# A change to a kernel

A Trainium2 kernel in raw Bass. Each change is traced through the code before it is run; then its result is given, and at the end why.

## The inputs

From the reference program:

~~~python
kernel_name = 'mk_gnn_resnorm_d1_gnn_r8_2c994b'
~~~

The reference program's inputs, by name, type and shape:

~~~text
x: float32 [6250, 64]
src: int32 [206250]
dst: int32 [206250]
edge_attr_64: float32 [206250, 64]
L0_gnn_u: float32 [1, 16]
L0_gnn_W1a: float32 [128, 128]
L0_gnn_b1a: float32 [128]
L0_gnn_W1b: float32 [64, 128]
L0_gnn_b1b: float32 [64]
L0_gnn_W2a: float32 [128, 128]
L0_gnn_b2a: float32 [128]
L0_gnn_W2b: float32 [64, 128]
L0_gnn_b2b: float32 [64]
L0_gnn_Wr: float32 [64, 128]
L0_gnn_br: float32 [64]
~~~

## The kernel

This version passes the check below. Parts that the changes do not touch are left out, as marked.

~~~python
import numpy as np
import concourse.bass as bass
from concourse import mybir
from contextlib import ExitStack
N = 6250
E = 206250
D = 64
H = 128
GE = 512
NQ = 403
NT = 4 * NQ
NBK = 13
BQ = 31
BG = 2 * BQ
NC = 49
CL = NC + 1
R = 3
KC = 120
PART = 65
ROW = R * 3 * PART + 1
RUN = 14
CAP = 128 * RUN
# ... lines 23 to 30 left out
WIN = 64
PB = 13
LEAD = 44
FIRST = -LEAD // 2
# ... lines 35 to 41 stand in the diff
TABLES = BQ * (NBK - 1) - 2
TAILS = TABLES + 4
BIG = 1024.0
MAGIC = 12582912.0
EPS = 1e-5
# ... lines 47 to 53 stand in the diff
HALF = RUN * R // 2
def program(nc, xt, dstr, srcc, dstc, ea, wpk, cst, pos3, out):
    f32, bf16, i32, i16 = mybir.dt.float32, mybir.dt.bfloat16, mybir.dt.int32, mybir.dt.int16
    ALU, ACT, AX = mybir.AluOpType, mybir.ActivationFunctionType, mybir.AxisListType
    region = nc.dram_tensor("region", [ROWS, ROW // 2], i32, kind="Internal").ap()
# ... lines 59 to 62 left out
    with ctx:
        def sb(name, shape, dt=f32):
            return ctx.enter_context(nc.sbuf_tensor(name, shape, dt))
        def pb(name, n):
            return ctx.enter_context(nc.psum_tensor(name, [128, n], f32))
        def sem(name):
            return ctx.enter_context(nc.semaphore(name))
        W = sb("W", [128, W_ALL])
        C = sb("C", [128, C_ALL])
        ident = C[:, C_ID:C_ID + 128]
        pos_of = sb("pos_of", [128, R, 128], i16)
        trib = sb("trib", [128, 128], bf16)
        oneb = sb("oneb", [128, 128], bf16)
# ... lines 76 to 82 stand in the diff
        Wc = sb("Wc", [128, D])
        WRX = sb("WRX", [65, D])
        G = sb("G", [64, D])
        di = sb("di", [128, 4, GE], i32)
        base = sb("base", [128, 4])
        wf = sb("wf", [128, 4])
        wb = sb("wb", [128, 4], i32)
# ... lines 90 to 92 left out
        spi = sb("spi", [1, 4], i32)
        state = sb("state", [1, 8])
        trip = sb("trip", [1, 2], i32)
        baseB = sb("baseB", [128, NQ])
        sc = sb("sc", [128, NT], i32)
# ... lines 98 to 123 stand in the diff
        Dz = sb("Dz", [128, 2, 3, BG])
        S = sb("S", [128, 4, 2, 128], bf16)
        dsum = sb("dsum", [KC, 2, 8])
        dest = sb("dest", [KC, 8 * NDC], i32)
        ntot = sb("ntot", [NC, 1])
# ... lines 129 to 142 left out
        Z = sb("Z", [128, 2, 3, 8, PART])
        Zb = Z[:, :, :, :, :].bitcast(bf16)
        Dzb = Dz[:, :, :, :].bitcast(bf16)
        M = sb("M", [128, 2, 4, R, 128], bf16)
# ... lines 147 to 152 left out
        OH = sb("OH", [128, 2, RUN, R, 128], bf16)
# ... lines 154 to 173 left out
        gw = gbuf[:, :, :].bitcast(i32)
        zero = gw[:, 2, 2048:2048 + ROW // 2]
        HH = pb("HH", 512)
        MS = pb("MS", 512)
        CK = pb("CK", 512)
# ... lines 179 to 185 stand in the diff
            return 128 if b < 3 else NQ - 384
        def quads_of(c):
            return min(CQ, NQ - CQ * c)
        def bank4(n):
            return (PA, PBk)[n // 2 % 2][:, 512 * (n % 2):512 * (n % 2) + 512]
        (p_c, p_w, p_sc, p_f, p_g, p_v, p_k, p_t, p_s, p_P, p_pz, p_pt) = [sem(f"p{i}") for i in range(12)]
        p_xt = [sem(f"p_xt{k}") for k in range(4)]
        p_di = [sem(f"p_di{b}") for b in range(4)]
        def ptiles(n):
            return min(4, NC - 4 * n)
        with nc.Block() as block:
            @block.sync
            def _(e):
                e.dma_start(C[:, :], cst).then_inc(p_c, 16)
# ... lines 200 to 210 left out
            def _(e):
# ... lines 212 to 218 left out
                def fold(k, o, i):
                    e.wait_ge(p_f, k)
                    e.activation(o, i, ACT.Copy).then_inc(p_g, 1)
                fold(1, WRX[0:64, :], HH[0:64, 0:D])
                fold(2, G[:, :], MS[0:64, 0:D])
                for n in range(PB):
                    w = 128 * ptiles(n)
                    e.wait_ge(p_P, n + 1)
                    e.activation(pz(n)[:, 0:w], bank4(n)[:, 0:w], ACT.Copy).then_inc(p_pz, 1)
                fold(4, Wc[:, :], HH[:, 0:D])
                fold(5, WRX[64:65, :], MS[64:65, 0:D])
                e.wait_ge(p_k, 16)
            @block.gpsimd
            def _(e):
                e.memset(Z[:, :, :, :, :], 0.0).then_inc(p_t, 1)
# ... lines 234 to 240 stand in the diff
                e.memset(Dz[:, :, :, :], 0.0)
                e.memset(BS[:, :, :, :, :], 0.0)
                e.memset(ind[:, :], 0.0).then_inc(p_t, 1)
                e.wait_ge(p_t, 2)
                e.memset(ind[:, 62:63], 1.0)
                e.memset(Z[:, :, 1, :, 64:65], 1.0).then_inc(p_t, 1)
            @block.vector
            def _(e):
                turn = [0]
                def then(ins):
                    turn[0] += 1
                    ins.then_inc(p_v, 1)
                    e.wait_ge(p_v, turn[0])
# ... lines 254 to 264 stand in the diff
                for b in range(4):
                    n = rowsof(b)
                    e.wait_ge(p_di[b], 16)
                    e.tensor_reduce(base[0:n, b:b + 1], di[0:n, b, :], AX.X, ALU.min)
                    then(e.tensor_reduce(big[0:n, b:b + 1], di[0:n, b, :], AX.X, ALU.max))
                    e.tensor_tensor(span[0:n, b:b + 1], big[0:n, b:b + 1], base[0:n, b:b + 1], ALU.subtract)
                e.wait_ge(p_w, 16)
                e.tensor_copy(pw[0:64, :, :], W[0:64, None, W_E:W_E + H].to_broadcast([64, 4, H]))
# ... lines 273 to 282 left out
            def _(e):
# ... lines 284 to 287 left out
                e.matmul(HH[:, 0:D], C[0:64, C_ID2:C_ID2 + 2 * D], mid, start=False, stop=True).then_inc(p_f, 1)
                e.matmul(MS[0:64, 0:D], W[0:64, W_RZ:W_RZ + D], mid, start=True, stop=True).then_inc(p_f, 1)
                for n in range(PB):
# ... lines 291 to 294 left out
                    for t in range(ptiles(n)):
                        last = e.matmul(bank4(n)[:, 128 * t:128 * t + 128],
                                        xta[:, 512 * n + 128 * t:512 * n + 128 * t + 128],
                                        W[0:65, W_XA:W_XA + H], start=True, stop=True)
                    last.then_inc(p_P, 1)
                    if n == 8:
                        e.wait_ge(p_s, 1)
                        e.matmul(RK[0:1, 0:128], span[:, 4:5], ident, start=True, stop=True).then_inc(p_f, 1)
# ... lines 303 to 305 left out
                e.matmul(MS[64:65, 0:D], W[0:64, W_BR:W_BR + 1], mid, start=False, stop=True).then_inc(p_f, 1)
        trips = nc.alloc_registers("trips", engines=mybir.ALL_ENGINES)
        nc.regs_mov(trips, 1)
        s_ch = [sem(f"s_ch{i}") for i in range(NB)]
        s_pw = [sem(f"s_pw{i}") for i in range(4)]
        s_sc = [sem(f"s_sc{i}") for i in range(NS)]
        s_gb = [sem(f"s_gb{i}") for i in range(3)]
        s_kw = [sem(f"s_kw{i}") for i in range(4)]
        s_nx = [sem(f"s_nx{i}") for i in range(2)]
# ... lines 315 to 327 stand in the diff
        def block_at(i, lag):
            return (i + lag) // BQ if (i + lag) % BQ == 0 and 0 <= (i + lag) // BQ < NBK else None
        def pe_ranks(i):
# ... lines 331 to 337 stand in the diff
        pe_count = {2 * FIRST - 1: 0}
        for i in range(2 * FIRST, 2 * NP + 4):
            pe_count[i] = pe_count[i - 1] + pe_ranks(i)
        def of_pair(m):
            return min(2, NQ - 2 * m)
# ... lines 343 to 348 left out
        with nc.Fori(0, trips) as _k:
            with nc.Block() as block:
                @block.sync
                def _(e):
# ... lines 353 to 366 left out
                    def load_window(q):
# ... lines 368 to 370 left out
                        e.dma_start(pw[64:128, q % 4, :], ptab[bass.ds(w, WIN), :]).then_inc(s_pw[q % 4], 16)
# ... lines 372 to 404 left out
                def _(e):
# ... lines 406 to 430 left out
                    def permute(q, h, beside=None):
                        P = (PA, PBk)[h]
# ... lines 433 to 437 left out
                        for j in range(R):
                            for t in range(2):
                                last = e.matmul(P[:, 256 * j:256 * j + 3 * PART].rearrange("p (k f) -> p k f", k=3),
# ... lines 441 to 443 left out
                                if (j, t) == (R - 1, 1):
                                    last.then_inc((s_pA, s_pB)[h], 1)
                                if beside is not None and (j, t) in ((0, 1), (2, 0)):
                                    message(beside, 2 * h + j // 2)
                    def rank(i, beside=None):
                        if not pe_ranks(i):
                            for j in range(4 if beside is not None else 0):
                                message(beside, j)
                            return
                        if 0 <= i + 4 < NQ:
# ... lines 454 to 469 stand in the diff
                            e.wait_ge(s_tab, 5)
                        if i == TABLES + 3:
                            e.wait_ge(s_tab, 12)
                        last = None
                        if beside is not None:
                            message(beside, 0)
                        q = i + 42
                        if 0 <= q < NQ:
                            e.wait_ge(s_oc, q // 2 + 1)
                            k = q % BQ
                            last = e.matmul(CK[:, 0:4 * CL], ind[:, 30 - k:158 - k],
                                            OC[:, q % OCN, :, :].rearrange("p t c -> p (t c)"),
                                            start=k == 0, stop=k == BQ - 1)
                        if beside is not None:
# ... lines 484 to 507 stand in the diff
                            e.matmul(RK[:, 0:4 * CL], trib[:, :], OC[:, q % OCN, :, :].rearrange("p t c -> p (t c)"),
                                     start=True, stop=False)
                        if beside is not None:
                            message(beside, 2)
                        if 0 <= q < NQ:
                            last = e.matmul(RK[:, 0:4 * CL], sel[:, k:k + 1].to_broadcast([128, 128]),
                                            BS[:, b % 2, :, :, :].rearrange("p g t c -> p (g t c)"),
# ... lines 515 to 518 left out
                        if 0 <= q < NQ:
                            b = q // BQ
                            e.wait_ge(s_S, q // 2 + 1)
                            for g in range(2):
                                k = 2 * (q % BQ) + g
                                at_g = Q_DEST + 3 * ((2 * q + g) % 8)
                                last = e.matmul(RK[:, at_g:at_g + 3], S[:, q % 4, g, :],
                                                Dzb[:, b % 2, :, 2 * k + 1], start=True, stop=True)
                        if i == TABLES + 1:
                            e.wait_ge(s_tab, 2)
# ... lines 529 to 535 stand in the diff
                            last = e.matmul(RK[:, Q_MORE:Q_MORE + 1], C[0:1, C_ONES:C_ONES + 128], state[0:1, 2:3],
                                            start=True, stop=True)
                        last.then_inc(s_rk, 1)
# ... lines 539 to 557 left out
                    def gather_sum(c):
# ... lines 559 to 562 left out
                        for k in range(RUN):
                            if k % TR == 0:
                                e.wait_ge(s_OHv, 2 * c + k // TR + 1)
                            for j in range(R):
                                last = e.matmul(o, OH[:, c % 2, k, j, :],
                                                gb[:, c % 3, ROW * k + 3 * PART * j:ROW * k + 3 * PART * (j + 1)],
                                                start=k == 0 and j == 0, stop=k == RUN - 1 and j == R - 1)
                        last.then_inc(s_acc, 1)
                    def turn(n):
# ... lines 572 to 574 left out
                        for k in range(in_batch(n)):
                            last = e.transpose(PBk[0:64, 512 * (n % 2) + 128 * k:512 * (n % 2) + 128 * k + 128],
                                               NTb[:, n % 2, k, :], ident)
                        last.then_inc(s_tx, 1)
                    def first(n):
# ... lines 580 to 586 left out
                    def second(n):
# ... lines 588 to 591 left out
                        for k in range(in_batch(n)):
# ... lines 593 to 595 left out
                            last = e.matmul(o, xo[:, n % 2, p], WRX[:, :], start=False, stop=True)
                        last.then_inc(s_y, 1)
# ... lines 598 to 600 left out
                    e.wait_ge(s_r, NP)
                    e.wait_ge(s_tail, 2 * NDC)
# ... lines 603 to 611 left out
                    for n in range((NC - 1 - 6) // 4, NBAT):
                        if n > (NC - 1 - 6) // 4:
                            turn(n)
                        if n > (NC - 1 - 7) // 4:
                            first(n)
# ... lines 617 to 619 left out
                def _(e):
                    def relu(q):
                        e.wait_ge(s_h, q + 1)
# ... lines 623 to 638 stand in the diff
                        if g >= NS:
                            e.wait_ge(s_sc[g % NS], 16 * (g // NS))
                        if g == 0:
                            for b in range(4):
                                e.wait_ge(s_kw[b], 16)
                        P = (PA, PBk)[h]
                        e.activation(stb[:, g % NS, 0:9 * PART].rearrange("p (j f) -> p j f", j=R),
                                     P[0:KC, 0:768].rearrange("p (j f) -> p j f", j=R)[:, :, 0:3 * PART],
                                     ACT.Copy).then_inc((s_eA, s_eB)[h], 1)
# ... lines 648 to 658 stand in the diff
                        if 0 <= m < NP:
                            copy_x(m)
                    def copy_zt(n):
# ... lines 662 to 665 left out
                        e.activation(ZT[0:64, n % 2, 0:w], PBk[0:64, 512 * (n % 2):512 * (n % 2) + w],
                                     ACT.Copy).then_inc(s_zt, 1)
# ... lines 668 to 686 left out
                    def ids(c):
# ... lines 688 to 692 left out
                        e.activation(ids2[:, c % 2, :, :].rearrange("p (k j) u -> p k j u", j=R),
                                     of.to_broadcast([128, RUN, R, 2]), ACT.Copy).then_inc(s_id, 1)
# ... lines 695 to 702 left out
                def _(e):
                    links = [0]
                    def link(ins):
                        links[0] += 1
                        ins.then_inc(s_ch1, 1)
                    def after_link():
                        e.wait_ge(s_ch1, links[0])
                    def windows(b):
                        n = rowsof(b)
                        e.tensor_scalar(wb[0:n, b:b + 1], base[0:n, b:b + 1], float(NX - WIN), None, ALU.min)
                        e.tensor_scalar(wf[0:n, b:b + 1], base[0:n, b:b + 1], float(NX - WIN), None, ALU.min).then_inc(s_sw, 1)
                        e.tensor_scalar(diag[0:n, b, 0:n], C[0:n, C_ID:C_ID + n], base[0:n, b:b + 1], None,
                                        ALU.mult).then_inc(s_dg, 1)
                    def keys(b):
                        n = rowsof(b)
                        e.wait_ge(s_sw, b + 1)
                        e.tensor_scalar(keyb[0:n, b, :], di[0:n, b, :], wf[0:n, b:b + 1], None, ALU.subtract).then_inc(s_key, 1)
# ... lines 720 to 726 stand in the diff
                                        baseB[:, BQ * b:BQ * b + BQ, None].to_broadcast([128, BQ, 4]),
# ... lines 728 to 745 stand in the diff
                        e.tensor_tensor(OC[:, q % OCN:q % OCN + of_pair(m), :, :].rearrange(
                                            "p q t (c u) -> p (q t) c u", u=2),
                                        clsb[:, :].rearrange("p (c u) -> p c u", u=2)[:, None, :, :].to_broadcast(
                                            [128, n, CL // 2, 2]),
                                        cls[:, k:k + n, None, :].to_broadcast([128, n, CL // 2, 2]),
                                        ALU.is_equal).then_inc(s_oc, 1)
# ... lines 752 to 756 left out
                    def rest(m):
                        n = 4 * of_pair(m)
                        e.wait_ge(s_x, m + 1)
                        e.tensor_tensor(Z[:, m % 2, 1, 0:n, 0:D],
                                        MS[:, 0:n * D].rearrange("p (j f) -> p j f", f=D),
                                        Zb[:, m % 2, 0, 0:n, 1:2 * D:2], ALU.subtract).then_inc(s_r, 1)
                    def low(m):
                        n = 4 * of_pair(m)
                        e.wait_ge(s_r, m + 1)
                        e.tensor_tensor(Zb[:, m % 2, 2, 0:n, 1:2 * D:2], Z[:, m % 2, 1, 0:n, 0:D],
                                        Zb[:, m % 2, 1, 0:n, 1:2 * D:2], ALU.subtract).then_inc(s_l, 1)
                    def places(q, h):
                        if h == 0:
                            e.wait_ge(s_dst, q + 1)
                            if q >= 2:
                                e.wait_ge(s_pB, q - 1)
                        for t in (2 * h, 2 * h + 1):
                            last = e.tensor_scalar(M[:, q % 2, t, :, :], pos_of[:, :, :], pos[:, q % 16, t:t + 1], None,
                                                   ALU.is_equal)
                        if h:
                            last.then_inc(s_M, 1)
# ... lines 778 to 824 stand in the diff
                        link(e.tensor_tensor(Dz[0:CL, b % 2, 1, :], Dz[0:CL, b % 2, 0, :], Dzb[0:CL, b % 2, 0, 1::2],
                                             ALU.subtract))
                        after_link()
                        link(e.tensor_tensor(Dzb[0:CL, b % 2, 2, 1::2], Dz[0:CL, b % 2, 1, :], Dzb[0:CL, b % 2, 1, 1::2],
                                             ALU.subtract))
                    def stair(m):
                        q, n = 2 * m, 2 * of_pair(m)
                        e.wait_ge(s_ch1, LINKS * ((q + of_pair(m) - 1) // BQ) + LINKS)
                        if q >= 4:
                            e.wait_ge(s_rk, pe_count[q - 3 - 4])
                        k = 2 * (q % (2 * BQ))
                        e.tensor_tensor(S[0:CL, q % 4:q % 4 + of_pair(m), :, 0:KC].rearrange(
# ... lines 837 to 840 left out
                                        ALU.is_ge).then_inc(s_S, 1)
                    def destinations(q):
                        c = q // 4
                        n = 2 * min(4, NQ - 4 * c)
                        e.tensor_reduce(dsum[:, c % 2, 0:n], RK[0:KC, Q_DEST:Q_DEST + 3 * n].rearrange("p (g k) -> p g k", k=3),
                                        AX.X, ALU.add).then_inc(s_tail, 1)
                        e.wait_ge(s_tail, 2 * c + 1)
# ... lines 848 to 854 stand in the diff
                    def tables():
                        e.tensor_scalar(vrow[:, :], RK[:, Q_OFF:Q_OFF + NC], col(C_14P), None, ALU.is_gt).then_inc(s_tab, 1)
                        e.tensor_reduce(state[0:1, 1:2], RK[0:1, Q_OFT:Q_OFT + NC], AX.X, ALU.max).then_inc(s_tab, 1)
                        e.tensor_copy(ntwo[:, :], RK[0:TP, Q_MORE + 1:Q_MORE + 2]).then_inc(s_tab, 1)
                        e.wait_ge(s_tab, 5)
                        e.tensor_scalar(over[:, :], ntwo[:, :], float(CAP), float(OVER), ALU.is_ge, ALU.mult)
                        e.tensor_tensor(wrow[:, :], vrow[:, :], C[:, C_ROWX:C_ROWX + NC], ALU.mult).then_inc(s_tab, 1)
                        e.wait_ge(s_tab, 6)
                        e.tensor_scalar(idx2[:, :], wrow[:, :], float(ZROW), None, ALU.add).then_inc(s_tab, 1)
                        e.tensor_scalar(state[0:1, 2:3], state[0:1, 1:2], float(CAP), None, ALU.is_gt).then_inc(s_tab, 1)
                        e.wait_ge(s_tab, 8)
                        e.scalar_tensor_tensor(state[0:1, 3:4], state[0:1, 2:3], -1.0, state[0:1, 0:1], ALU.add,
                                               ALU.add).then_inc(s_tab, 1)
                        e.wait_ge(s_tab, 9)
                        e.tensor_copy(state[0:1, 0:1], state[0:1, 3:4])
                        e.scalar_tensor_tensor(state[0:1, 5:6], state[0:1, 3:4], 0.0, state[0:1, 4:5], ALU.is_gt,
                                               ALU.add).then_inc(s_tab, 1)
                        e.wait_ge(s_tab, 10)
                        e.tensor_copy(state[0:1, 4:5], state[0:1, 5:6])
                        e.tensor_copy(trip[0:1, 0:1], state[0:1, 5:6])
                        e.scalar_tensor_tensor(tidx[:, :], C[0:TP, C_TAIL:C_TAIL + TR], ntwo[:, 0:1],
                                               over[:, 0:1].to_broadcast([TP, TR]), ALU.add, ALU.add).then_inc(s_tab, 1)
                    def next_pass():
                        e.tensor_copy(moreB[:, :], RK[:, Q_MORE:Q_MORE + 1]).then_inc(s_tab, 1)
                        e.wait_ge(s_tab, 12)
                        e.tensor_scalar(step64[:, :], moreB[:, :], -float(WIN), float(WIN), ALU.mult, ALU.add).then_inc(s_tab, 1)
                        e.tensor_scalar(kt1[:, 0:1], qs[:, :], float(CAP), moreB[0:CL, :], ALU.add,
                                        ALU.mult).then_inc(s_tab, 1)
# ... lines 883 to 889 stand in the diff
                        e.wait_ge(s_rk, pe_count[i])
                        if 0 <= i + 5 < NQ:
# ... lines 892 to 899 stand in the diff
                            chain_places(block_at(i, 10))
                        if block_at(i, 7) is not None:
                            chain_steps(block_at(i, 7))
# ... lines 903 to 908 left out
                    for b in range(4):
                        keys(b)
                    e.wait_ge(s_bb, 4)
# ... lines 912 to 924 stand in the diff
                        if 0 <= m + 3 < NP:
                            stair(m + 3)
                        if 0 <= 2 * m - 1 < NQ:
                            places(2 * m - 1, 0)
                            places(2 * m - 1, 1)
# ... lines 930 to 940 stand in the diff
                        e.wait_ge(s_id, c + 1)
                        if c >= 2:
                            e.wait_ge(s_acc, c - 1)
                        for h in range(2):
                            e.tensor_tensor(
                                OH[:, c % 2, TR * h:TR * h + TR, :, :].rearrange("p k j (n u) -> p (k j) n u", u=2),
                                lane2[:, None, :, :].to_broadcast([128, HALF, 64, 2]),
                                ids2[:, c % 2, HALF * h:HALF * h + HALF, None, :].to_broadcast([128, HALF, 64, 2]),
                                ALU.is_equal).then_inc(s_OHv, 1)
                    def add(p):
# ... lines 951 to 954 left out
                        e.tensor_tensor(t[:, :, 0:D], t[:, :, 0:D], a[:, 0:n, 0:D], ALU.add).then_inc(s_ad, 1)
                        e.wait_ge(s_ad, 3 * p + 1)
                        e.tensor_tensor(t, t, a[:, 0:n, PART:2 * PART], ALU.add).then_inc(s_ad, 1)
                        e.wait_ge(s_ad, 3 * p + 2)
                        e.tensor_tensor(t, t, a[:, 0:n, 2 * PART:3 * PART], ALU.add).then_inc(s_ad, 1)
                    def mean(n):
# ... lines 961 to 964 left out
                        e.tensor_tensor(bt[:, 0:k, :], W[:, None, W_BB:W_BB + D].to_broadcast([128, k, D]),
                                        t[:, :, D:D + 1].to_broadcast([128, k, D]), ALU.mult).then_inc(s_sw, 1)
# ... lines 967 to 969 left out
                        e.tensor_tensor(ut[:, 0:k, :], bt[:, 0:k, :], t[:, :, 0:D], ALU.add).then_inc(s_sw, 1)
# ... lines 971 to 973 left out
                        e.tensor_tensor(NTb[:, n % 2, 0:k, :], ut[:, 0:k, :],
                                        cnt[:, n % 2, 3, 0:k, None].to_broadcast([128, k, D]), ALU.mult).then_inc(s_nt, 1)
                    def variance(n):
# ... lines 977 to 980 left out
                        e.tensor_reduce(cnt[:, n % 2, 1, 0:k], sq[:, n % 2, 0:k, :], AX.X, ALU.add).then_inc(s_var, 1)
                    def finish(n):
# ... lines 983 to 988 left out
                        e.tensor_tensor(ob[:, n % 3, 0:k, :], (MS, RK)[n % 2][:, 0:D * k].rearrange("p (k f) -> p k f", f=D),
                                        cnt[:, n % 2, 0, 0:k, None].to_broadcast([128, k, D]), ALU.mult).then_inc(s_fin, 1)
# ... lines 991 to 1008 left out
                def _(e):
                    e.memset(zero, 0).then_inc(s_zz, 1)
                    for g in range(2 * NQ):
                        q, h = g // 2, g % 2
                        e.wait_ge((s_eA, s_eB)[h], q + 1)
                        if h == 0 and q % 4 == 0:
                            e.wait_ge(s_tail, 2 * (q // 4) + 2)
# ... lines 1016 to 1018 left out
                        if h == 1 and 0 <= r < TR:
                            if r == 0:
                                e.wait_ge(s_tab, 11)
# ... lines 1022 to 1040 left out
def constants():
# ... lines 1042 to 1045 left out
    c[0:64, C_ID2:C_ID2 + 64] = c[0:64, C_ID2 + 64:C_ID2 + 128] = np.eye(64)
    c[:, C_CLS:C_CLS + CL] = 128.0 * np.arange(CL)
    c[:, C_IOTA:C_IOTA + KC] = np.arange(KC)
    c[:, C_ROT:C_ROT + BG] = 128.0 * (np.arange(BG) % NROT)
    c[0:CL, C_DIFF:C_DIFF + CL] = np.eye(CL) - np.eye(CL, k=1)
    c[:, C_ROWX:C_ROWX + NC] = (STRIDE // RUN) * np.arange(NC)[None, :] + p[:, None] + MARGIN // RUN - ZROW
    c[:, C_TRI:C_TRI + 128] = np.triu(np.ones((128, 128)), 1) + BIG * np.eye(128)
# ... lines 1053 to 1065 stand in the diff
    c[:, C_EPS] = EPS
    return c
def places():
# ... lines 1069 to 1106 left out
~~~

## The check

Each version is built for the chip and then run in the instruction-level simulator with its race detector on. The run must end, and the outputs must be finite and agree with the reference within bounds. A version can fail by a data race, a semaphore race, a deadlock, NaN or inf, wrong values, a read of memory that it has not written, or a refusal by the build. The simulator fills memory that was never written with NaN and refuses most reads of bytes that still belong to an earlier tile. The race detector takes semaphore waits and drains, with what follows from them, as order. Queue order serves between TensorE's matmuls and transposes, except in the row-tile case below; on another engine it does not order a compute instruction's write after an earlier compute instruction's read, whatever the distance. It also counts as data races, when nothing orders them, two engines on one PSUM bank and 32-partition quadrant, reads included; two matmuls from different row tiles of one tiling mode into one bank and quadrant; and two Pool instructions in which different Q7 cores both read or both write the same 16 partitions, the cores being counted from each operand's start partition. A wait on an engine's compute instruction covers its earlier compute instructions. Most reads of SBUF or PSUM bytes last written under another tensor's name are refused, padding included.

## Change 1, to the kernel above

~~~diff
--- before.py
+++ after.py
@@ -35,7 +35,9 @@
 OCN = 40
 NB = 3
 CQ = 2
-LINKS = 20
+PARTS = 5
+LINKS = 11
+COPIES = 3
 NP = -(-NQ // 2)
 NDC = -(-NQ // 4)
 NS = 8
@@ -47,7 +49,7 @@
 TW = 65
 W_E, W_XA, W_1B, W_2O, W_2B, W_RZ, W_RX, W_B2A, W_B2B, W_BR, W_BB, W_ALL = (
     0, 128, 256, 320, 448, 576, 640, 768, 769, 770, 771, 835)
-C_ID, C_MID, C_ID2, C_CLS, C_IOTA, C_ROT, C_DIFF, C_ROWX, C_TRI, C_TRI50, C_SEL, C_LANE, C_ONES, C_P64, C_KT, C_14P, C_DC, C_MASK, C_TAIL, C_EPS, C_TWO, C_ALL = (
+C_ID, C_MID, C_ID2, C_CLS, C_IOTA, C_ROT, C_DIFF, C_ROWX, C_TRI, C_TRI50, C_SEL, C_LANE, C_ONES, C_P64, C_KT, C_14P, C_DC, C_NEVER, C_TAIL, C_EPS, C_TWO, C_ALL = (
     0, 128, 192, 320, 370, 490, 552, 602, 651, 779, 829, 891, 1019, 1147, 1148, 1149, 1150, 1151, 1152, 1166, 1168, 1266)
 TR = RUN // 2
 TP = 2 * NC
@@ -76,7 +78,8 @@
         tri50 = sb("tri50", [CL, CL], bf16)
         sel = sb("sel", [128, BQ], bf16)
         ind = sb("ind", [128, 192], bf16)
-        idb = sb("idb", [64, BQ], bf16)
+        rotb = sb("rotb", [1, BG], bf16)
+        tri51 = sb("tri51", [CL, CL], bf16)
         clsb = sb("clsb", [128, CL], bf16)
         iotab = sb("iotab", [CL, KC], bf16)
         laneb = sb("laneb", [128, 128], bf16)
@@ -98,26 +101,19 @@
         dc = sb("dc", [128, NT], i32)
         lid = sb("lid", [128, 4 * 4 * BQ])
         cls = sb("cls", [128, 2 * 4 * BQ, 2], bf16)
-        kd = sb("kd", [128, 4 * BQ])
-        off_lo = sb("off_lo", [128, 4 * BQ])
-        off_any = sb("off_any", [128, 4 * BQ])
+        kd = sb("kd", [128, 4 * BQ], i32)
+        off_any = sb("off_any", [128, 4 * BQ], i32)
         hi = sb("hi", [128, 4 * BQ], i32)
         OC = sb("OC", [128, OCN, 4, CL], bf16)
         pos = sb("pos", [128, 16, 4])
         kt1 = sb("kt1", [CL, BG])
-        kt2 = sb("kt2", [CL, BG])
-        kc = sb("kc", [CL, BG])
         kcb = sb("kcb", [CL, BG], bf16)
         oneg = sb("oneg", [CL, BG])
-        run_in = sb("run_in", [CL, BG])
+        run_in = sb("run_in", [CL, 2, BG])
         at = sb("at", [CL, BG])
-        inside = sb("inside", [CL, BG])
-        end = sb("end", [CL, BG])
-        use = sb("use", [CL, BG])
-        dd = sb("dd", [CL, 4, BG])
-        carry = sb("carry", [CL, 2])
+        dd = sb("dd", [CL, 3, BG])
+        carry = sb("carry", [CL, 1])
         qs = sb("qs", [CL, 1])
-        offs = sb("offs", [CL, 2, BG])
         offs2 = sb("offs2", [CL, 2 * BG, 2], bf16)
         cntS = sb("cntS", [64, 4, CL], bf16)
         BS = sb("BS", [128, 2, 2, 2, CL], bf16)
@@ -179,7 +175,7 @@
         PA = pb("PA", 1024)
         PBk = pb("PBk", 1024)
         RK = pb("RK", 512)
-        Q_OFT, Q_OFF, Q_DEST, Q_MORE = 200, 400, 464, 490
+        Q_OFT, Q_OFI, Q_OFF, Q_DEST, Q_MORE = 200, 300, 400, 464, 490
         def col(c, p=128):
             return C[0:p, c:c + 1]
         def rowsof(b):
@@ -234,7 +230,6 @@
                 e.memset(T[:, :, :], 0.0)
                 e.memset(stg[:, :, :], 0.0)
                 e.memset(oneg[:, :], 1.0)
-                e.memset(carry[:, :], 0.0)
                 e.memset(qs[:, :], 0.0)
                 e.memset(state[:, :], 1.0)
                 e.memset(S[:, :, :, :], 0.0)
@@ -254,11 +249,15 @@
                 e.memset(span[:, :], 0.0)
                 then(e.memset(base[:, :], 0.0))
                 e.memset(oneb[:, :], 1.0)
+                e.memset(cntS[32:64, 1::2, :], 0.0)
+                e.memset(cntS[32:64, 0::2, :], 1.0)
                 e.wait_ge(p_c, 16)
                 e.tensor_copy(trib[:, :], C[:, C_TRI:C_TRI + 128])
                 e.tensor_copy(tri50[:, :], C[0:CL, C_TRI50:C_TRI50 + CL])
                 e.tensor_copy(sel[:, :], C[:, C_SEL:C_SEL + BQ])
-                e.tensor_copy(idb[32:32 + BQ, :], C[32:32 + BQ, C_ID + 32:C_ID + 32 + BQ])
+                e.tensor_copy(rotb[:, :], C[0:1, C_ROT:C_ROT + BG])
+                e.tensor_copy(carry[:, :], C[0:CL, C_NEVER:C_NEVER + 1])
+                e.tensor_tensor(tri51[:, :], C[0:CL, C_TRI50:C_TRI50 + CL], C[0:CL, C_ID:C_ID + CL], ALU.add)
                 e.tensor_copy(clsb[:, :], C[:, C_CLS:C_CLS + CL])
                 e.tensor_copy(iotab[:, :], C[0:CL, C_IOTA:C_IOTA + KC])
                 e.tensor_copy(laneb[:, :], C[:, C_LANE:C_LANE + 128])
@@ -315,13 +314,13 @@
         s_ob = [sem(f"s_ob{i}") for i in range(3)]
         s_xo = [sem(f"s_xo{i}") for i in range(2)]
         (s_key, s_dg, s_bb, s_bc, s_zz,
-         s_idx, s_oc, s_rk, s_ch1, s_S, s_dst, s_tab, s_tail,
+         s_idx, s_oc, s_rk, s_ch1, s_cc, s_S, s_dst, s_tab, s_tail,
          s_oh, s_h, s_relu, s_msg, s_x, s_r, s_l, s_M, s_pA, s_pB, s_eA, s_eB,
          s_OHv, s_acc, s_ad, s_nt, s_tx, s_zt, s_z1, s_r1, s_y, s_sq, s_var, s_rt, s_fin, s_sw, s_zr, s_zs, s_id) = [
-            sem(f"s{i}") for i in range(42)]
+            sem(f"s{i}") for i in range(43)]
         again = [*s_ch, *s_pw, *s_sc, *s_gb, *s_kw, *s_nx, *s_ob, *s_xo,
                  s_key, s_dg, s_bb, s_bc, s_zz,
-                 s_idx, s_oc, s_rk, s_ch1, s_S, s_dst, s_tab, s_tail,
+                 s_idx, s_oc, s_rk, s_ch1, s_cc, s_S, s_dst, s_tab, s_tail,
                  s_oh, s_h, s_relu, s_msg, s_x, s_r, s_l, s_M, s_pA, s_pB, s_eA, s_eB,
                  s_OHv, s_acc, s_ad, s_nt, s_tx, s_zt, s_z1, s_r1, s_y, s_sq, s_var, s_rt, s_fin, s_sw, s_zr, s_zs, s_id]
         TURNS = range(FIRST, NP + 2)
@@ -331,7 +330,7 @@
             return (0 <= i + 42 < NQ or 0 <= i + 5 < NQ or 0 <= i + 4 < NQ or block_at(i, 11) is not None
                     or block_at(i, 10) is not None or block_at(i, 7) is not None or i in (TABLES + 1, TABLES + 2))
         def dve_ranks(i):
-            return (0 <= i + 5 < NQ or block_at(i, 12) is not None or block_at(i, 11) is not None
+            return (0 <= i + 5 < NQ or block_at(i, 11) is not None
                     or block_at(i, 10) is not None or block_at(i, 7) is not None
                     or (0 <= i + 4 < NQ and ((i + 4) % 4 == 3 or i + 4 == NQ - 1))
                     or i in (TABLES + 1, TABLES + 2))
@@ -454,16 +453,17 @@
                             e.wait_ge(s_dst, i + 5)
                         b = block_at(i - 1, 12)
                         if b is not None:
-                            e.wait_ge(s_ch1, LINKS * b + 2)
+                            e.wait_ge(s_cc, COPIES * b + 2)
                         b = block_at(i - 1, 11)
                         if b is not None:
-                            e.wait_ge(s_ch1, LINKS * b + 3)
+                            e.wait_ge(s_ch1, LINKS * b + 1)
                         b = block_at(i - 1, 10)
                         if b is not None:
-                            e.wait_ge(s_ch1, LINKS * b + 7)
+                            e.wait_ge(s_ch1, LINKS * b + 5)
+                            e.wait_ge(s_cc, COPIES * b + 3)
                         b = block_at(i - 1, 7)
                         if b is not None:
-                            e.wait_ge(s_ch1, LINKS * b + 18)
+                            e.wait_ge(s_ch1, LINKS * b + 9)
                         if 0 <= i + 3 < NQ and (i + 3) % 4 == 3:
                             e.wait_ge(s_tail, 2 * ((i + 3) // 4) + 1)
                         if i == TABLES + 2:
@@ -484,24 +484,28 @@
                             message(beside, 1)
                         b = block_at(i, 11)
                         if b is not None:
-                            e.wait_ge(s_ch1, LINKS * b + 2)
+                            e.wait_ge(s_cc, COPIES * b + 1)
                             for g in range(2):
                                 for t in range(2):
                                     last = e.matmul(RK[0:CL, Q_OFF + g:Q_OFF + BG:2],
-                                                    cntS[32:32 + BQ, 2 * g + t, :], idb[32:32 + BQ, :],
+                                                    cntS[32:64, 2 * g + t, :], sel[32:64, :],
                                                     start=t == 0, stop=t == 1)
                         b = block_at(i, 10)
                         if b is not None:
-                            e.wait_ge(s_ch1, LINKS * b + 6)
+                            e.wait_ge(s_ch1, LINKS * b + 2)
                             e.matmul(RK[0:CL, Q_OFF:Q_OFF + BG], tri50[:, :], kcb[:, :], start=True, stop=True)
+                            e.matmul(RK[0:CL, Q_OFI:Q_OFI + BG], tri51[:, :], kcb[:, :], start=True, stop=False)
+                            e.matmul(RK[0:CL, Q_OFI:Q_OFI + BG], oneb[0:1, 0:CL], rotb[:, :], start=False, stop=True)
                             for g in range(2):
                                 last = e.matmul(RK[0:BQ, Q_OFT + CL * g:Q_OFT + CL * g + CL],
                                                 kcb[:, g::2], tri50[:, :], start=True, stop=True)
                         b = block_at(i, 7)
                         if b is not None:
-                            e.wait_ge(s_ch1, LINKS * b + 17)
-                            last = e.matmul(RK[0:CL, Q_OFF:Q_OFF + BG], C[0:CL, C_DIFF:C_DIFF + CL], dd[:, 3, :],
-                                            start=True, stop=True)
+                            e.wait_ge(s_ch1, LINKS * b + 8)
+                            e.matmul(RK[0:CL, Q_OFF:Q_OFF + BG], C[0:CL, C_DIFF:C_DIFF + CL], dd[:, 2, :],
+                                     start=True, stop=False)
+                            last = e.matmul(RK[0:CL, Q_OFF:Q_OFF + BG], C[0:1, C_ID:C_ID + CL],
+                                            C[0:1, C_ROT:C_ROT + BG], start=False, stop=True)
                         q = i + 5
                         if 0 <= q < NQ:
                             b, k = q // BQ, q % BQ
@@ -529,7 +533,7 @@
                             e.matmul(RK[:, Q_OFF:Q_OFF + NC], C[0:NC, C_ONES:C_ONES + 128], dgn[:, :], start=True, stop=True)
                             e.matmul(RK[0:TP, Q_MORE + 1:Q_MORE + 2], C[0:NC, C_TWO:C_TWO + TP], ntot[:, :],
                                      start=True, stop=True)
-                            last = e.matmul(RK[0:1, Q_OFT:Q_OFT + NC], carry[0:NC, NBK % 2:NBK % 2 + 1],
+                            last = e.matmul(RK[0:1, Q_OFT:Q_OFT + NC], run_in[0:NC, (NBK - 1) % 2, BG - 1:BG],
                                             C[0:NC, C_ID:C_ID + NC], start=True, stop=True)
                         if i == TABLES + 2:
                             e.wait_ge(s_tab, 8)
@@ -623,16 +627,32 @@
                         if q >= 2:
                             e.wait_ge(s_msg, q // 2)
                         e.activation(hT[:, q % 2, :], HH[:, :], ACT.Relu).then_inc(s_relu, 1)
+                    def copy_id(m):
+                        n = 4 * of_pair(m)
+                        if m >= 2:
+                            e.wait_ge(s_pB, 2 * m - 2)
+                        e.wait_ge(s_idx, PARTS * ((2 * m + of_pair(m) - 1) // BQ) + PARTS)
+                        k = 8 * m % (16 * BQ)
+                        e.activation(Z[:, m % 2, 0, 0:n, D], lid[:, k:k + n], ACT.Copy)
                     def copy_x(m):
                         n = 4 * of_pair(m)
                         e.wait_ge(s_msg, m + 1)
-                        if m >= 2:
-                            e.wait_ge(s_pB, 2 * m - 2)
                         e.activation(Z[:, m % 2, 0, 0:n, 0:D],
-                                     MS[:, 0:n * D].rearrange("p (j f) -> p j f", f=D), ACT.Copy)
-                        e.wait_ge(s_idx, 6 * ((2 * m + of_pair(m) - 1) // BQ) + 6)
-                        k = 8 * m % (16 * BQ)
-                        e.activation(Z[:, m % 2, 0, 0:n, D], lid[:, k:k + n], ACT.Copy).then_inc(s_x, 1)
+                                     MS[:, 0:n * D].rearrange("p (j f) -> p j f", f=D), ACT.Copy).then_inc(s_x, 1)
+                    def copy_chain(i):
+                        b = block_at(i, 12)
+                        if b is not None:
+                            e.wait_ge(s_rk, pe_count[i])
+                            e.activation(cntS[32:32 + BQ, :, :], CK[32:32 + BQ, 0:4 * CL].rearrange(
+                                "p (t c) -> p t c", t=4), ACT.Copy).then_inc(s_cc, 1)
+                            e.activation(BS[32:32 + BQ, b % 2, :, 1, :], CK[32:32 + BQ, 0:4 * CL].rearrange(
+                                "p (g t c) -> p g t c", g=2, t=2)[:, :, 0, :], ACT.Copy).then_inc(s_cc, 1)
+                        b = block_at(i, 10)
+                        if b is not None:
+                            e.wait_ge(s_rk, pe_count[i])
+                            e.activation(BS[0:BQ, b % 2, :, :, :], RK[0:BQ, Q_OFT:Q_OFT + 2 * CL].rearrange(
+                                "p (g c) -> p g c", g=2)[:, :, None, :].to_broadcast([BQ, 2, 2, CL]),
+                                ACT.Copy).then_inc(s_cc, 1)
                     def evict(q, h):
                         g = 2 * q + h
                         e.wait_ge((s_pA, s_pB)[h], q + 1)
@@ -648,11 +668,15 @@
                     for m in TURNS:
                         if 0 <= 2 * m < NQ:
                             relu(2 * m)
+                        copy_chain(2 * m - 1)
                         if 0 <= 2 * m - 3 < NQ:
                             evict(2 * m - 3, 0)
                             evict(2 * m - 3, 1)
                         if 0 <= 2 * m + 1 < NQ:
                             relu(2 * m + 1)
+                        copy_chain(2 * m)
+                        if 0 <= m < NP:
+                            copy_id(m)
                         if 0 <= 2 * m - 2 < NQ:
                             evict(2 * m - 2, 0)
                             evict(2 * m - 2, 1)
@@ -720,7 +744,7 @@
                     def index(b):
                         n = 4 * BQ
                         s, d = sc[:, n * b:n * b + n], dc[:, n * b:n * b + n]
-                        m = 6 * b
+                        m = PARTS * b
                         if b >= 4:
                             e.wait_ge(s_x, (BQ * (b - 3) + 1) // 2)
                         e.tensor_tensor(kd[:, :].rearrange("p (q t) -> p q t", t=4), d.rearrange("p (q t) -> p q t", t=4),
@@ -728,18 +752,15 @@
                                         ALU.subtract).then_inc(s_idx, 1)
                         e.tensor_scalar(hi[:, :], s, 0x7F80, None, ALU.bitwise_and).then_inc(s_idx, 1)
                         e.wait_ge(s_idx, m + 1)
-                        e.tensor_scalar(off_lo[:, :], kd[:, :], 0.0, None, ALU.is_lt).then_inc(s_idx, 1)
+                        e.tensor_scalar(off_any[:, :], kd[:, :], 0x7FC0, None, ALU.bitwise_and).then_inc(s_idx, 1)
                         e.wait_ge(s_idx, m + 2)
                         e.tensor_tensor(lid[:, n * (b % 4):n * (b % 4) + n], s, hi[:, :], ALU.subtract).then_inc(s_idx, 1)
                         e.wait_ge(s_idx, m + 3)
-                        e.scalar_tensor_tensor(off_any[:, :], kd[:, :], float(WIN - 1), off_lo[:, :], ALU.is_gt,
-                                               ALU.add).then_inc(s_idx, 1)
-                        e.wait_ge(s_idx, m + 5)
-                        e.scalar_tensor_tensor(cls[:, n * (b % 2):n * (b % 2) + n, :], off_any[:, :, None].to_broadcast([128, n, 2]), float(128 * NC),
+                        e.scalar_tensor_tensor(cls[:, n * (b % 2):n * (b % 2) + n, :], off_any[:, :, None].to_broadcast([128, n, 2]), float(128 * NC / WIN),
                                                hi[:, :, None].to_broadcast([128, n, 2]), ALU.mult, ALU.max).then_inc(s_idx, 1)
                     def classes(m):
                         q, n = 2 * m, 4 * of_pair(m)
-                        e.wait_ge(s_idx, 6 * ((q + of_pair(m) - 1) // BQ) + 6)
+                        e.wait_ge(s_idx, PARTS * ((q + of_pair(m) - 1) // BQ) + PARTS)
                         if q >= OCN:
                             e.wait_ge(s_rk, pe_count[q - OCN - 4])
                         k = 4 * (q % (2 * BQ))
@@ -778,47 +799,24 @@
                     def positions(q):
                         e.tensor_reduce(pos[:, q % 16, :], RK[:, 0:4 * CL].rearrange("p (t c) -> p t c", t=4), AX.X,
                                         ALU.max).then_inc(s_dst, 1)
-                    def chain_copy(b):
-                        link(e.tensor_copy(cntS[32:32 + BQ, :, :], CK[32:32 + BQ, 0:4 * CL].rearrange(
-                            "p (t c) -> p t c", t=4)))
-                        if b >= 2:
-                            e.wait_ge(s_rk, pe_count[BQ * (b - 1) - 1 - 5])
-                        link(e.tensor_copy(BS[32:32 + BQ, b % 2, :, 1, :], CK[32:32 + BQ, 0:4 * CL].rearrange(
-                            "p (g t c) -> p g t c", g=2, t=2)[:, :, 0, :]))
                     def chain_counts(b):
-                        link(e.tensor_scalar(kt1[:, :], RK[0:CL, Q_OFF:Q_OFF + BG], 1.0 / 3, 0.3267, ALU.mult, ALU.add))
+                        link(e.tensor_scalar(kt1[:, :], RK[0:CL, Q_OFF:Q_OFF + BG], 1.0 / 3, MAGIC, ALU.mult, ALU.add))
                         after_link()
-                        link(e.tensor_scalar(kt2[:, :], kt1[:, :], MAGIC, None, ALU.add))
+                        link(e.tensor_scalar(kcb[:, :], kt1[:, :], MAGIC, None, ALU.subtract))
+                    def chain_places(b):
+                        first = carry[:, 0:1] if b == 0 else run_in[:, (b - 1) % 2, BG - 1:BG]
+                        link(e.tensor_copy(offs2[:, BG * (b % 2):BG * (b % 2) + BG, :],
+                                           RK[0:CL, Q_OFF:Q_OFF + BG, None].to_broadcast([CL, BG, 2])))
+                        link(e.tensor_tensor_scan(run_in[:, b % 2, :], oneg[:, :], kcb[:, :], first, ALU.mult, ALU.add))
                         after_link()
-                        link(e.tensor_scalar(kc[:, :], kt2[:, :], MAGIC, None, ALU.subtract))
+                        link(e.scalar_tensor_tensor(dd[:, 0, :], run_in[:, b % 2, :], C[0:CL, C_DC:C_DC + 1],
+                                                    RK[0:CL, Q_OFI:Q_OFI + BG], ALU.add, ALU.subtract))
+                    def chain_runs(b):
+                        link(e.tensor_tensor(at[:, :], run_in[:, b % 2, :], kcb[:, :], ALU.subtract))
                         after_link()
-                        link(e.tensor_copy(kcb[:, :], kc[:, :]))
-                    def chain_places(b):
-                        e.tensor_copy(offs[:, b % 2, :], RK[0:CL, Q_OFF:Q_OFF + BG])
-                        e.tensor_copy(offs2[:, BG * (b % 2):BG * (b % 2) + BG, :], RK[0:CL, Q_OFF:Q_OFF + BG, None].to_broadcast([CL, BG, 2]))
-                        link(e.tensor_copy(BS[0:BQ, b % 2, :, :, :], RK[0:BQ, Q_OFT:Q_OFT + 2 * CL].rearrange(
-                            "p (g c) -> p g c", g=2)[:, :, None, :].to_broadcast([BQ, 2, 2, CL])))
-                    def chain_runs(b):
+                        link(e.scalar_tensor_tensor(dd[:, 1, :], at[:, :], float(CAP), dd[:, 0, :], ALU.is_lt, ALU.mult))
                         after_link()
-                        link(e.tensor_tensor_scan(run_in[:, :], oneg[:, :], kc[:, :], 0.0, ALU.mult, ALU.add))
-                        after_link()
-                        link(e.scalar_tensor_tensor(at[:, :], run_in[:, :], carry[:, b % 2:b % 2 + 1], kc[:, :], ALU.add,
-                                                    ALU.subtract))
-                        link(e.tensor_tensor(carry[:, (b + 1) % 2:(b + 1) % 2 + 1], carry[:, b % 2:b % 2 + 1],
-                                             run_in[:, BG - 1:BG], ALU.add))
-                        after_link()
-                        link(e.tensor_scalar(inside[:, :], at[:, :], float(CAP), C[0:CL, C_MASK:C_MASK + 1], ALU.is_lt,
-                                             ALU.mult))
-                        link(e.tensor_tensor(end[:, :], at[:, :], kc[:, :], ALU.add))
-                        link(e.tensor_tensor(dd[:, 0, :], at[:, :], offs[:, b % 2, :], ALU.subtract))
-                        after_link()
-                        link(e.scalar_tensor_tensor(use[:, :], end[:, :], 0.0, inside[:, :], ALU.is_gt, ALU.mult))
-                        link(e.scalar_tensor_tensor(dd[:, 1, :], dd[:, 0, :], C[0:CL, C_DC:C_DC + 1],
-                                                    C[0:CL, C_ROT:C_ROT + BG], ALU.add, ALU.subtract))
-                        after_link()
-                        link(e.tensor_tensor(dd[:, 2, :], dd[:, 1, :], use[:, :], ALU.mult))
-                        after_link()
-                        link(e.tensor_tensor(dd[:, 3, :], dd[:, 2, :], C[0:CL, C_ROT:C_ROT + BG], ALU.add))
+                        link(e.scalar_tensor_tensor(dd[:, 2, :], run_in[:, b % 2, :], 0.0, dd[:, 1, :], ALU.is_gt, ALU.mult))
                     def chain_steps(b):
                         link(e.tensor_copy(Dz[0:CL, b % 2, 0, :], RK[0:CL, Q_OFF:Q_OFF + BG]))
                         after_link()
@@ -848,7 +846,7 @@
                         e.tensor_scalar(dest[:, 8 * c:8 * c + n], dsum[:, c % 2, 0:n], col(C_KT, KC), None,
                                         ALU.add).then_inc(s_tail, 1)
                     def totals():
-                        e.tensor_scalar(ntot[:, :], carry[0:NC, NBK % 2:NBK % 2 + 1], 0.0, float(CAP), ALU.max,
+                        e.tensor_scalar(ntot[:, :], run_in[0:NC, (NBK - 1) % 2, BG - 1:BG], 0.0, float(CAP), ALU.max,
                                         ALU.min).then_inc(s_tab, 1)
                         e.wait_ge(s_tab, 1)
                         e.tensor_scalar(dgn[:, :], C[0:NC, C_ID:C_ID + NC], ntot[:, 0:1], None, ALU.mult).then_inc(s_tab, 1)
@@ -883,7 +881,8 @@
                         e.wait_ge(s_tab, 14)
                         e.tensor_scalar(base[:, :], base[:, :], step64[:, 0:1], None, ALU.add)
                         e.tensor_copy(qs[:, :], kt1[:, 0:1])
-                        e.tensor_scalar(carry[:, 0:1], kt1[:, 0:1], -1.0, None, ALU.mult).then_inc(s_tab, 1)
+                        e.tensor_scalar(carry[:, :], kt1[:, 0:1], -1.0, C[0:CL, C_NEVER:C_NEVER + 1], ALU.mult,
+                                        ALU.add).then_inc(s_tab, 1)
                     def ranks(i):
                         if not dve_ranks(i):
                             return
@@ -892,8 +891,6 @@
                             positions(i + 5)
                         if 0 <= i + 4 < NQ and ((i + 4) % 4 == 3 or i + 4 == NQ - 1):
                             destinations(i + 4)
-                        if block_at(i, 12) is not None:
-                            chain_copy(block_at(i, 12))
                         if block_at(i, 11) is not None:
                             chain_counts(block_at(i, 11))
                         if block_at(i, 10) is not None:
@@ -912,13 +909,19 @@
                     e.tensor_copy(baseB[:, :], RK[:, 0:NQ]).then_inc(s_bc, 1)
                     e.wait_ge(s_bc, 1)
                     e.wait_ge(p_sc, 32)
+                    def busy(i):
+                        return (0 <= i + 4 < NQ and ((i + 4) % 4 == 3 or i + 4 == NQ - 1)) or any(
+                            block_at(i, lag) is not None for lag in (11, 10, 7))
+                    index(0)
                     for m in TURNS:
                         ranks(2 * m - 1)
+                        if 0 <= m + LEAD // 2 < NP and not busy(2 * m - 1):
+                            classes(m + LEAD // 2)
                         if 0 <= m - 1 < NP:
+                            rest(m - 1)
+                            low(m - 1)
                             places(2 * m - 2, 0)
                             places(2 * m - 2, 1)
-                            rest(m - 1)
-                            low(m - 1)
                         if 0 <= m + 1 < NP:
                             onehot(m + 1)
                         ranks(2 * m)
@@ -930,11 +933,11 @@
                         for i in (2 * m - 1, 2 * m):
                             if block_at(i, 10) is not None:
                                 chain_runs(block_at(i, 10))
-                        for i in (2 * m + LEAD, 2 * m + LEAD + 1):
-                            if i % BQ == 0 and i < NQ:
+                        if 0 <= m + LEAD // 2 < NP and busy(2 * m - 1):
+                            classes(m + LEAD // 2)
+                        for i in (2 * m + LEAD + 2, 2 * m + LEAD + 3):
+                            if i % BQ == 0 and 0 < i < NQ:
                                 index(i // BQ)
-                        if 0 <= m + LEAD // 2 < NP:
-                            classes(m + LEAD // 2)
                         if 2 * m == TABLES:
                             totals()
                     def same_node(c):
@@ -1053,13 +1056,14 @@
     c[0:CL, C_TRI50:C_TRI50 + CL] = np.triu(np.ones((CL, CL)), 1)
     c[0:BQ, C_SEL:C_SEL + BQ] = R * np.eye(BQ)
     c[32:32 + BQ, C_SEL:C_SEL + BQ] = np.eye(BQ)
+    c[32 + BQ, C_SEL:C_SEL + BQ] = 1.0
     c[:, C_LANE:C_LANE + 128] = p
     c[:, C_ONES:C_ONES + 128] = 1.0
     c[:, C_P64] = p % 64
     c[:, C_KT] = p + TRASH
     c[:, C_14P] = RUN * p
     c[:, C_DC] = STRIDE * p + MARGIN - TRASH
-    c[0:NC, C_MASK] = 1.0
+    c[NC:CL, C_NEVER] = 1e6
     c[0:TP, C_TAIL:C_TAIL + TR] = (STRIDE * (p[0:TP, None] % NC) + MARGIN + TR * (p[0:TP, None] // NC)
                                    + np.arange(TR))
     c[0:NC, C_TWO:C_TWO + TP] = np.tile(np.eye(NC), 2)
~~~

### Trace

1. Hunks in order.
- Constants: `PARTS=5`, `LINKS=11`, `COPIES=3`; C_MASK becomes C_NEVER.
- Buffers: `rotb` and `tri51` come in, `idb` goes. `kd` and `off_any` become int32. `run_in` gets two slots, `dd` three, `carry` one column. `offs`, `use`, `inside`, `end`, `kt2`, `kc` and `off_lo` go.
- PSUM: `Q_OFI = 300` in RK.
- Prelude: the Pool memset of `carry` goes. Vector sets `cntS` rows 32:64, `rotb`, `carry`, `tri51`.
- Semaphores: `s_cc` is added and the list has 43 entries. `dve_ranks` drops lag 12.
- TensorE: waits renumbered, `sel` replaces `idb`, OFI group added, rotation added by a K=1 matmul, final `carry` read replaced by `run_in`.
- ScalarE: `copy_id` is split out of `copy_x`. `copy_chain` reads CK and RK.
- Vector: `index` shortened, chain rewritten, loop reordered.
- Host constants: `sel` row 63 is 1, C_NEVER row 49 is 1e6.

2. Layout of RK. Positions hold 0:200, OFT 200:300 (2*50), OFI 300:362, OFF 400:462, DEST 464:488, MORE 490:492. Nothing overlaps. All of it is one 2 KiB bank, since `RK = pb("RK", 512)`.

3. Are the prelude bytes all written? `cntS` row 63 gets 1 in even slots and 0 in odd slots, and ScalarE later writes only rows 32:63. The Pool memset list does not name `cntS`, so there is no write clash with Pool. `sel[:, k:k+1]` also feeds the position matmul over 128 partitions. Does row 63 = 1 pollute it? `BS` row 63 is zero from `e.memset(BS...)` and is never rewritten, so it adds zero.

4. Count rounding. t=0 adds 1 and t=1 adds 0, so RK holds cnt+1. (cnt+1)/3 + MAGIC rounds to an integer: cnt 0 gives .333→0, 1 gives .667→1, 3 gives 1.33→1, 4 gives 1.67→2. That is the ceiling. `kcb` stays below 256 and is exact in bf16.

5. `index`. kd in 0..63 masks with 0x7FC0 to 0. 64 gives 64, -1 gives 0x7FC0, and -6250 is nonzero too. 98*64 = 6272 = class 49. A mask result of 128 gives 12544, which matches no class. Such an edge gets no BIG in its maximum: rank plus offsets stay well under 1024. The filling of `pos_of` is left out, so whether such a value can match there is not shown; class 49 only went to the `TRASH` rows anyway. Increments are kd 1, hi 2, off_any 3, lid 4, cls 5. The waits m+1, m+2 and m+3 cover the inputs of off_any, lid and cls.

6. Timing of `index`. Turn -22 covers blocks starting at q=2,3, and `index(0)` runs before the loop. Block 1 (q=31) is indexed at m with 2m+47=31, m=-8. `classes(15)` covers q=30,31 at m=-7, one turn later. For b=4 the wait is s_x≥16, and lid slot 0 was last read by `copy_id(15)`, which ScalarE issues ahead of the `copy_x(15)` that increments. Closed.

7. Chain arithmetic. OFI = inclusive sum of kcb + rot, so `run_in + DC - OFI` equals the old at - offs + DC - rot. DIFF telescopes, so rot survives only in row 0, supplied by `C[0:1, C_ID:C_ID+CL]`, which is e0. Class 49 starts at 1e6, so at<CAP fails and its dd is 0, as the mask gave. 1e6 plus counts stays below 2^24.

8. Link numbers for block b: counts 1,2; offs2 3, scan 4, dd0 5; at 6, dd1 7, dd2 8; steps 9,10,11. TensorE waits +1 after lag 11, +2 before lag 10, +5 after it, +8 before lag 7, +9 after. All agree. The scan reads `kcb` after s_rk, which TensorE gave only after link 2. The slot `(b-1)%2` of `run_in` was finished a block before.

9. Row tiles. `cntS[32:64]` sits at row 32, `oneb[0:1]` at row 0, both into RK. Between them stands `e.wait_ge(s_ch1, LINKS*b+2)`, whose links follow s_rk of the lag-11 rank. Ordered.

10. CK. At lag 12, ScalarE waits `s_rk >= pe_count[i]`, copies twice, and TensorE waits `s_cc >= COPIES*b+2` in the next rank. Vector no longer touches CK there. At i=-12, b=0: ordered against the next write.

11. RK at lag 10, b=0, i=-10. TensorE's rank(-10) fills OFF, OFI and OFT and increments s_rk to pe_count[-10]. Two engines then go. ScalarE, in turn m=-5 through `copy_chain(2 * m)`:
`e.wait_ge(s_rk, pe_count[i])`, then reads `RK[0:BQ, Q_OFT:Q_OFT + 2 * CL]`, partitions 0:31, and increments s_cc to 3.
Vector, `ranks(-10)`: `e.wait_ge(s_rk, pe_count[i])`, then `chain_places(0)` reads `RK[0:CL, Q_OFF:...]` and later `RK[0:CL, Q_OFI:...]`, partitions 0:50.
Is there an order between these reads? Vector's printed code never waits on s_cc; only TensorE does. ScalarE's `copy_chain` never waits on s_ch1. Both are released by the same s_rk value. TensorE's waits for `s_ch1 +5` and `s_cc +3` come afterwards and protect its next write, not one reader from the other.

12. Do disjoint columns help? The Trainium skill's PSUM page says ScalarE-read against VectorE-read on one bank and 32-partition quadrant collides, disjoint columns included, and the check counts reads. Quadrant 0 of RK is shared. The old code had both reads on Vector. For b=1, i=21, `positions(26)` also reads all of RK on Vector beside the ScalarE copy, so it recurs.

13. Other places. `copy_id(m)` waits s_pB before writing Z and reads lid after PARTS*(block)+PARTS, and `copy_x(m)` follows on the same queue, so its x part inherits the s_pB wait. Moving `rest` and `low` ahead of `places` keeps their waits. `totals` reads `run_in` slot 0 (b=12). No cycle appears: the s_cc waits in TensorE depend only on ScalarE copies released by an earlier rank.

14. Weighing. Arithmetic, counts and buffers hold up. The fault is the unordered pair of RK reads, ScalarE's OFT copy against Vector's `chain_places`, met at i=-10 in the first pass and present on every schedule, because no semaphore separates them. The forecast is a reported PSUM bank conflict.

Verdict before the run: it fails with a data race (chance of passing: 5 in 100).

### Result

The version failed with a data race.

~~~text
PsumBankConflict: PSUM bank conflict (core 0): Activation READ(RK) and the earlier DVE READ(RK) both use PSUM bank 7, partitions 0-31, and nothing orders them: the earlier instruction is DVE instruction #81 and engine Activation is only synchronized with DVE instructions through #80.
Prior Instruction I-29087 : DVE TensorCopy wait:S[s7]>=33 out=[dt.bfloat16@offs2_set:[[248, 50], [1, 124]]] in=[dt.float32@RK_set+400:[[512, 50], [1, 62], [0, 2]]]  update:S[s8]++1
Current Instruction I-24034 : ACT Activation wait:S[s7]>=33 out=[dt.bfloat16@BS_set:[[400, 31], [1, 200]]] in=[dt.float32@RK_set+200:[[512, 31], [50, 2], [0, 2], [1, 50]], 0, 1, 0] func=ActivationFunctionType.Copy  update:S[s9]++1
~~~

## Trying a fix

Steps 11 and 12 found it: Activation I-24034 reads `RK_set+200` and DVE I-29087 reads `RK_set+400`, both released by s7 at 33, on bank 7, partitions 0-31. A repair must order ScalarE's copy after Vector's last RK read of that rank, link 5.

~~~diff
--- before.py
+++ after.py
@@ -651,4 +651,5 @@
                         if b is not None:
                             e.wait_ge(s_rk, pe_count[i])
+                            e.wait_ge(s_ch1, LINKS * b + 5)
                             e.activation(BS[0:BQ, b % 2, :, :, :], RK[0:BQ, Q_OFT:Q_OFT + 2 * CL].rearrange(
                                 "p (g c) -> p g c", g=2)[:, :, None, :].to_broadcast([BQ, 2, 2, CL]),
~~~

Link 5 follows `positions`, `destinations` and all RK reads of `chain_places`, so they precede the copy. Vector next reads RK after a later `s_rk`, which TensorE gives only after `COPIES * b + 3`. The new risk is a cycle, but Vector reaches link 5 without this copy, and the ScalarE work it needs seems to come earlier. No count changes. A second fault hidden by the early stop is the larger risk. Chance of passing: 76 in 100.

The patched version passed the check.

The run confirms, in the simulator, that the wait on link 5 ends the conflict and causes no deadlock; the patched version was not run on a chip. The cure keeps the copy on ScalarE and gives up its overlap with `chain_places`, the scan of link 4 included, which reads no RK. The forecast's "seems to come earlier" rests partly on left-out lines. The try's "A repair must order ScalarE's copy after Vector's last RK read" is too strict: the opposite order, with Vector waiting on `s_cc` before its first RK read of that rank, would also separate the reads. That version was not run, and its freedom from a cycle would again rest partly on left-out lines.

## Why change 1 failed

The rule that decides the case is that two engines may not use one PSUM bank and 32-partition quadrant unordered, reads against reads included. It comes from the message and the stated check, and the PSUM page agrees. Before the change the `BS` copy sat in `chain_places` on Vector, in one queue with the other RK reads.

A chip could be harmed if the two reads overlap in time, which nothing in the failing version prevents: the PSUM page measured overlapping ScalarE-read with VectorE-read on one bank and quadrant as raising `PSUM_COLLISION`, mostly with wrong data. This kernel on a chip: not run.

The trace in hindsight. Steps 11 and 12 decided it. Step 12 is false in "reads all of RK": `positions` reads `RK[:, 0:4 * CL]`, columns 0 to 199, on all partitions; the bank is the same, so the recurrence it claims for block 1 (i = 21, `positions(26)`) still holds in the failing code, but no run shows it. Step 5 rested partly on the left-out filling of `pos_of` and on an unproved bound, "well under 1024". Step 13 is false in saying that TensorE's `s_cc` waits depend only on copies released by an earlier rank: those copies also stand behind `relu` and `evict` in ScalarE's queue. The patched version's pass shows no deadlock from this. The trace never checked the removed wait `pe_count[BQ * (b - 1) - 1 - 5]` before the `BS` write; ScalarE's wait for the later `pe_count[i]`, i = 31b - 12, covers it. The patched version's pass bears out, for the simulator only, the rounding, class masking, rotation matmul and CK copies together, none of them tested alone.

To carry over. When a copy out of PSUM moves to another engine, list every read or write by another engine that nothing orders before or after the copy, those released by the same semaphore value among them, and compare bank and 32-partition quadrant, not columns; two reads collide too, and a later wait on the writing engine does not order the readers.
